# A change to a kernel

A Trainium2 kernel in raw Bass. Each change is traced through the code before it is run; then its result is given, and at the end why.

## The inputs

From the reference program:

~~~python
kernel_name = 'mk_lm_tower_d2_tok_ids1024_r4_85170c'
~~~

The reference program's inputs, by name, type and shape:

~~~text
x: int32 [8, 1024]
L0_tok_embed_table: float32 [64, 256]
L0_tok_conv_w: float32 [256, 256, 4]
L0_tok_conv_b: float32 [256]
L0_tok_norm_w: float32 [256]
L0_attn_conv_w: float32 [512, 256, 3]
L0_attn_conv_b: float32 [512]
L0_attn_in_w: float32 [512, 512]
L0_attn_in_b: float32 [512]
L0_attn_A_log: float32 [512, 16]
L0_attn_Dskip: float32 [512]
L0_attn_dt_w: float32 [512, 512]
L0_attn_dt_b: float32 [512]
L0_attn_Bp_w: float32 [16, 512]
L0_attn_Bp_b: float32 [16]
L0_attn_Cp_w: float32 [16, 512]
L0_attn_Cp_b: float32 [16]
L0_attn_out_w: float32 [256, 512]
L0_attn_out_b: float32 [256]
L0_ffn_gate_W: float32 [256, 4]
L0_ffn_gate_b: float32 [4]
L0_ffn_W1: float32 [4, 256, 256]
L0_ffn_b1: float32 [4, 256]
L0_ffn_g1: float32 [4, 256]
L0_ffn_be1: float32 [4, 256]
L0_ffn_W2: float32 [4, 256, 256]
L0_ffn_b2: float32 [4, 256]
L0_ffn_g2: float32 [4, 256]
L0_ffn_be2: float32 [4, 256]
L1_attn_W_qkv: float32 [256, 768]
L1_attn_W_o: float32 [256, 256]
L1_ffn_tile_sigs: float32 [8, 32]
L1_ffn_W: float32 [8, 256, 256]
L1_ffn_b: float32 [8, 256]
~~~

## The kernel

This version passes the check below. Parts that the changes do not touch are left out, as marked.

~~~python
from contextlib import ExitStack
import numpy as np
import concourse.bass as bass
from concourse import mybir
ALU = mybir.AluOpType
ACT = mybir.ActivationFunctionType
F32 = mybir.dt.float32
BF16 = mybir.dt.bfloat16
I32 = mybir.dt.int32
AX_X = mybir.AxisListType.X
P = 128
B = 8
S = 1024
D = 256
NT = S // P
DC = D // P
HALF = 512
NH = S // HALF
VOCAB = 64
TAPS = 4
E = 512
EC = E // P
NS = 16
K3 = 3
NE = 4
HEADS = 16
DH = 16
QUADS = HEADS // 4
TILES = 8
PDIM = 32
RMS_EPS = 1.1920929e-07
LN_EPS = 1e-05
MASKED = -1e30
class Signal:
    def __init__(self, sem, per_batch, start):
        self.sem, self.per_batch, self.start = sem, per_batch, start
    def at(self, b, n):
        return b * self.per_batch + (n + self.start)
class Chain:
    def __init__(self, eng, signal, base):
        self.eng, self.sem, self.base, self.n = eng, signal.sem, base, 0
    def step(self, ins):
        self.n += 1
        ins.then_inc(self.sem, 1)
    def settle(self):
        self.eng.wait_ge(self.sem, self.base + self.n)
MAX_GROUPS = [(i, c * HALF, min((i + 1) * P - c * HALF, HALF), (i * P) // HALF == c)
              for i in range(NT) for c in range(NH) if c * HALF < (i + 1) * P]
PROB_GROUPS = [(i, max(half * HALF, i * P), (half + 1) * HALF - max(half * HALF, i * P), i * P >= half * HALF)
               for half in range(NH) for i in range(NT) if i * P < (half + 1) * HALF]
def by_heads(groups, banks):
    units = []
    for group in groups:
        size = banks * (2 if group[2] <= HALF // 2 else 1)
        units += [(*group, tuple(range(j, j + size))) for j in range(0, 4, size)]
    return units
MAX_UNITS = by_heads(MAX_GROUPS, 1)
PROB_UNITS = by_heads(PROB_GROUPS, 2)
RAW = len(MAX_UNITS)
UNITS = len(PROB_UNITS)
HALF_UNITS = sum(t0 < HALF for i, t0, cols, diag, heads in PROB_UNITS)
FULL = [heads[-1] == 3 for i, t0, cols, diag, heads in PROB_UNITS]
SLOTS = 2
LAG = SLOTS
PROBS = 4
EARLY = 8
STACKS = 3
U_ORDER = [(0, 0), (1, 0), (0, 1), (1, 1)] + [(c, half) for c in range(2, EC) for half in range(NH)]
Q_PARTS = (0, 0, 1, 1, 0, 2)
K_PARTS = (0, 1, 0, 1, 2, 0)
STACK = DH * len(Q_PARTS)
SHIFT = 3
BIAS_ROWS = 96
TILES_IN_SCAN = EC * NS
RING = 4
LEAD = 2
POOL_STATES = ()
SCAN_TILES = [(k // NS, k % NS) for k in range(TILES_IN_SCAN)]
BY_POOL = [n in POOL_STATES for c, n in SCAN_TILES]
def made_before(k, by_pool):
    return sum(made == by_pool for made in BY_POOL[:k])
DVE_DRIVES = made_before(TILES_IN_SCAN, False)
POOL_DRIVES = made_before(TILES_IN_SCAN, True)
STEPS = NE * NT // 2
DT_BANKS = (2, 6, 4, 4)
SINGLE = 13
SOFTEN = (5, 6, 7, 8)
FINISH = (10, 12)
def decay_slot(k):
    return 0 if k < SINGLE else k % 2
def turn_plan(g):
    plan = []
    for n in range(UNITS + LAG):
        side = []
        if g + 1 < QUADS and EARLY + 2 * n < RAW:
            side += [("raw", g + 1, EARLY + 2 * n), ("raw", g + 1, EARLY + 2 * n + 1)]
        if g > 0 and n == 1:
            side.append(("y", g - 1, 1))
        if n == HALF_UNITS + LAG + 1:
            side.append(("y", g, 0))
        if g + 1 < QUADS and n == (RAW - EARLY) // 2 + 1:
            side.append(("rows", g + 1, 0))
        early = 2 * (n - (UNITS + LAG)) + EARLY
        if g + 2 < QUADS and early >= 0:
            side += [("raw", g + 2, early), ("raw", g + 2, early + 1)]
        plan.append(side)
    return plan
FIRST = [("raw", 0, k) for k in range(RAW)] + [("rows", 0, 0)] + [("raw", 1, k) for k in range(EARLY)]
PLANS = [turn_plan(g) for g in range(QUADS)]
LAST = [("y", QUADS - 1, 1)]
SIDE = {unit: k for k, unit in enumerate(FIRST + [u for plan in PLANS for side in plan for u in side] + LAST)}
assert len(SIDE) == QUADS * (RAW + 1 + NH)
def side_bank(at):
    return 4 + at % 4 if at < RAW else at % 2
def build(nc, a, out):
    with ExitStack() as ctx:
        def sb(name, shape, dt=F32):
            return ctx.enter_context(nc.sbuf_tensor(name, shape, dt))
        def signal(name, per_batch=0, start=0):
            return Signal(ctx.enter_context(nc.semaphore(name)), per_batch, start)
        ident = sb("ident", [P, P])
        ident_bf = sb("ident_bf", [P, P], BF16)
        mask_rows = sb("mask_rows", [P, P], BF16)
        mask_cols = sb("mask_cols", [P, P], BF16)
        ones_row = sb("ones_row", [1, P])
        ones_bf = sb("ones_bf", [BIAS_ROWS, P], BF16)
        vocab_col = sb("vocab_col", [P, 1])
        norm_w = sb("norm_w", [P, D])
        table = sb("table", [P, 3, 2, 2 * D], BF16)
        rms_eps = sb("rms_eps", [P, 1])
        ln_eps = sb("ln_eps", [P, 1])
        conv_in = sb("conv_in", [P, K3, DC, E])
        u_bias = sb("u_bias", [P, EC])
        in_b = sb("in_b", [P, EC])
        conv_b = sb("conv_b", [P, EC])
        dt_w = sb("dt_w", [P, EC, E])
        dt_b = sb("dt_b", [P, EC])
        bc_w = sb("bc_w", [P, EC, 2 * NS])
        bc_b = sb("bc_b", [2 * NS, 1])
        neg_a = sb("neg_a", [P, NS, EC])
        d_skip = sb("d_skip", [P, EC])
        out_w = sb("out_w", [P, EC, D])
        out_w_turned = sb("out_w_turned", [P, EC, D])
        skip_diag = sb("skip_diag", [P, EC, P // 2])
        pick_state = sb("pick_state", [3 * 2 * NS, 2 * NS, P], BF16)
        gate_w = sb("gate_w", [P, DC, NE])
        gate_b = sb("gate_b", [1, NE])
        bias = sb("bias", [BIAS_ROWS, 2 * NE + 1, D], BF16)
        g1 = sb("g1", [P, NE, DC])
        be1 = sb("be1", [P, NE, DC])
        g2 = sb("g2", [P, NE, D])
        be2 = sb("be2", [NE, D])
        w_o = sb("w_o", [P, DC, D])
        route = sb("route", [P, NT, TILES])
        route_b = sb("route_b", [P, NT, D])
        w_stream = sb("w_stream", [P, 8 * DC * D])
        w_moe = w_stream[:, :].rearrange("p (l e c n) -> p l e c n", l=2, e=NE, c=DC)
        w_route = w_stream[:, :].rearrange("p (t c n) -> p t c n", t=TILES, c=DC)
        w_v = sb("w_v", [P, DC, D])
        h = sb("h", [P, NT, D])
        xn = sb("xn", [P, NT, D])
        xT = sb("xT", [P, DC, S + 2])
        stats = sb("stats", [P, NT, 6])
        mv = sb("mv", [P, NT, 2])
        deviation = sb("deviation", [P, NT])
        rstd = sb("rstd", [P, NT])
        exp_bn = sb("exp_bn", [P, 2, 2, 2, 6])
        exp_mv = sb("exp_mv", [P, 2, 2, 2, 2])
        exp_dev = sb("exp_dev", [P, 2, 2, 2])
        exp_rstd = sb("exp_rstd", [P, 2, 2, 2])
        scores4 = sb("scores4", [P, NT, NE])
        top = sb("top", [P, NT])
        beats = sb("beats", [P, NT, NE, NE])
        rank = sb("rank", [P, NT, NE])
        gate = sb("gate", [P, NT, NE])
        neg_max = sb("neg_max", [P, NT, 4])
        max_parts = sb("max_parts", [P, NT, 4, SHIFT], BF16)
        den_rec = sb("den_rec", [P, NH, NT // NH, 4])
        part_max = sb("part_max", [P, NT, NH, 4])
        buf_u = sb("buf_u", [P, EC * S])
        buf_delta = sb("buf_delta", [P, EC * S])
        buf_du = sb("buf_du", [P, EC * S])
        buf_y = sb("buf_y", [P, EC * S])
        buf_decay = sb("buf_decay", [P, EC * S])
        buf_scan = sb("buf_scan", [P, 4 * S])
        conv_in_w = buf_decay[:, 0:EC * K3 * D].rearrange("p (e k n) -> p e k n", e=EC, k=K3)
# ... lines 187 to 244 left out
        c_dram = nc.dram_tensor("c_rows_dram", (NS, S), F32, kind="Internal").ap()
        qk_dram = nc.dram_tensor("qk_parts", (4, SHIFT, P, S), BF16, kind="Internal").ap()
        ps = ctx.enter_context(nc.psum_tensor("ps", [P, 8, HALF], F32))
        def heads_view(bank, cols, heads):
            if len(heads) == 2:
                return ps[:, bank:bank + 2, 0:cols]
            return ps[:, bank:bank + 2, :].rearrange("p r (h s) -> p (r h) s", h=2)[:, :, 0:cols]
        def raw_view(bank, cols, heads):
            return ps[:, bank, 0:len(heads) * (HALF // len(heads))]\
                .rearrange("p (h s) -> p h s", h=len(heads))[:, :, 0:cols]
        def probs_view(slot, cols, heads):
            if len(heads) == 2:
                return probs[:, slot, :, 0:cols]
            return probs[:, slot, :, :].rearrange("p r (h s) -> p (r h) s", h=2)[:, :, 0:cols]
# ... lines 259 to 261 left out
        def tile_bank(i):
            return ps[:, i // 2, (i % 2) * D:(i % 2 + 1) * D]
        def span(i):
            return slice(1 + i * P, 1 + (i + 1) * P)
# ... lines 266 to 290 left out
        dt_mm = signal("dt_mm", EC * NH)
        dt_pre = signal("dt_pre", EC * NH - NH)
        dt_abs = signal("dt_abs", NH + EC - 1)
        dt_relu = signal("dt_relu", NH + EC - 1)
# ... lines 295 to 300 left out
        bc_split = signal("bc_split", 1)
        b_rows_mm = signal("b_rows_mm", TILES_IN_SCAN)
        b_copied = signal("b_copied", POOL_DRIVES)
        c_saved = signal("c_saved", 16)
        c_in = [signal(f"c_in{r}", 16 * TILES_IN_SCAN // RING) for r in range(RING)]
        decay_ready = signal("decay_ready", TILES_IN_SCAN)
        drive_made = signal("drive_made", DVE_DRIVES)
        drive_pooled = signal("drive_pooled", POOL_DRIVES, start=2)
        scan_ready = signal("scan_ready", TILES_IN_SCAN, start=RING)
        read_out = signal("read_out", TILES_IN_SCAN, start=RING)
        y_added = signal("y_added", TILES_IN_SCAN, start=RING)
        y_out = signal("y_out", EC - 1 + NH)
        mix_mm = signal("mix_mm", NT // 2)
# ... lines 314 to 376 left out
        ALL_IN = 16 * len(loads)
        def wait_b_used(eng, b, k):
            if BY_POOL[k]:
                eng.wait_ge(b_copied.sem, b_copied.at(b, made_before(k + 1, True)))
            else:
                eng.wait_ge(drive_made.sem, drive_made.at(b, made_before(k + 1, False)))
        def alone(eng):
            eng.sem_inc(passed.sem, 1)
        passed = signal("passed")
        block = ctx.enter_context(nc.Block())
        @block.sync
        def _(sp):
# ... lines 389 to 392 left out
            def place_quad(b, g):
                for r, which in enumerate((Q_PARTS, K_PARTS)):
                    for m, t in enumerate(which):
                        src = qk_dram[2 * (g // 2) + r, t].rearrange("(q j d) s -> q d j s", q=2, j=4)[g % 2]
                        sp.dma_start(stack[g % STACKS][r][DH * m:DH * (m + 1), :, :], src).then_inc(placed[g].sem, 16)
            def place_rows(b, g):
                sp.wait_ge(side_read.sem, side_read.at(b, SIDE["rows", g, 0] + 1))
                for j in range(4):
                    sp.dma_start(stack[g % STACKS][0][STACK:STACK + SHIFT, j, :],
                                 max_rows[SHIFT * j:SHIFT * (j + 1), g % 2, :]).then_inc(rows_placed[g].sem, 16)
            def load_ids(b):
                for j in range(TAPS):
                    late = TAPS - 1 - j
                    half = slice((j % 2) * VOCAB, (j % 2 + 1) * VOCAB)
                    sp.dma_start(ids[half, j // 2, late:S],
                                 a["x"][b, 0:S - late].partition_broadcast(VOCAB)).then_inc(ids_in.sem, 16)
# ... lines 409 to 411 left out
            with sp.Fori(0, B) as b:
                sp.wait_ge(route_mm.sem, route_mm.at(b, 0))
                sp.dma_start(w_stream[:, :], a["w_moe"]).then_inc(moe_w_in.sem, 16)
                sp.wait_ge(read_out.sem, read_out.at(b, 0))
                alone(sp)
                sp.wait_ge(bc_split.sem, bc_split.at(b, 1))
                alone(sp)
                sp.dma_start(c_dram, bc_full[NS:2 * NS, :]).then_inc(c_saved.sem, 16)
                sp.wait_ge(c_saved.sem, c_saved.at(b, 16))
                alone(sp)
                for k, (c, n) in enumerate(SCAN_TILES):
                    sp.wait_ge(read_out.sem, read_out.at(b, k + 1 - RING))
                    alone(sp)
                    sp.dma_start(c_rows[:, k % RING, :], c_dram[n].partition_broadcast(P))\
                      .then_inc(c_in[k % RING].sem, 16)
# ... lines 427 to 462 left out
        def _(pool):
# ... lines 464 to 476 left out
            with pool.Fori(0, B) as b:
                def pool_drive(k):
                    at = made_before(k, True)
                    pool.wait_ge(b_copied.sem, b_copied.at(b, at + 1))
                    pool.wait_ge(scan_ready.sem, scan_ready.at(b, k + 1 - RING))
                    nc.gpsimd.tensor_tensor(drive[k % RING], du[:, SCAN_TILES[k][0], :], b_rows[:, at % 2, :],
                                            ALU.mult).then_inc(drive_pooled.sem, 1)
                def finish_delta(c, part):
                    if part == 0:
                        pool.wait_ge(sp_ln.sem, sp_ln.at(b, c + 1))
                        nc.gpsimd.tensor_tensor(delta[:, c, :], delta[:, c, :], du[:, c, :],
                                                ALU.add).then_inc(delta_ready.sem, 1)
                    else:
                        pool.wait_ge(delta_ready.sem, delta_ready.at(b, c + 1))
                        nc.gpsimd.tensor_tensor(du[:, c, :], delta[:, c, :], u[:, c, :],
                                                ALU.mult).then_inc(du_rest.sem, 1)
                for k, (c, n) in enumerate(SCAN_TILES):
                    if c + 1 < EC and n in FINISH:
                        finish_delta(c + 1, FINISH.index(n))
                    if k + LEAD < TILES_IN_SCAN and BY_POOL[k + LEAD]:
                        pool_drive(k + LEAD)
                    pool.wait_ge(c_in[k % RING].sem, c_in[k % RING].at(b, 16 * (k // RING + 1)))
                    pool.wait_ge(scan_ready.sem, scan_ready.at(b, k + 1))
                    nc.gpsimd.tensor_tensor(scan[:, k % RING, :], scan[:, k % RING, :], c_rows[:, k % RING, :],
                                            ALU.mult).then_inc(read_out.sem, 1)
                pool.wait_ge(mix_mm.sem, mix_mm.at(b, NT // 2))
                alone(pool)
                for r in range(2):
                    pool.memset(stack[r][1][STACK:STACK + SHIFT, :, :], 1.0).then_inc(att_set.sem, 1)
                    pool.wait_ge(att_set.sem, att_set.at(b, r + 1))
                    alone(pool)
                for s in range(STEPS):
                    e, p = s // (NT // 2), s % (NT // 2)
# ... lines 510 to 518 left out
                    pool.wait_ge(out_scaled.sem, out_scaled.at(b, s + 1))
                    nc.gpsimd.tensor_tensor(h[:, tiles, :], h[:, tiles, :], z2[:, s % 2, :, :],
                                            ALU.add).then_inc(out_added.sem, 1)
                pool.wait_ge(out_mm.sem, out_mm.at(b, STEPS))
                pool.wait_ge(out_added.sem, out_added.at(b, STEPS))
                alone(pool)
                pool.memset(v_ext[:, :, :], 1.0).then_inc(att_set.sem, 1)
                pool.wait_ge(att_set.sem, att_set.at(b, 3))
                for n in range(4):
                    pool.wait_ge(part_mid.sem, part_mid.at(b, n + 1))
                    if n >= 2:
                        pool.wait_ge(parts_out[n - 2].sem, parts_out[n - 2].at(b, 16))
                    nc.gpsimd.tensor_tensor(parts[:, n % 2, 2, :], plain[:, n % 2, :], parts[:, n % 2, 1, :],
                                            ALU.subtract).then_inc(part_low.sem, 1)
                for n in range(2, 4):
                    pool.wait_ge(parts_out[n].sem, parts_out[n].at(b, 16))
                alone(pool)
                pool.memset(stack[2][1][STACK:STACK + SHIFT, :, :], 1.0).then_inc(att_set.sem, 1)
                pool.wait_ge(qk_turned.sem, qk_turned.at(b, 8))
                pool.wait_ge(att_set.sem, att_set.at(b, 4))
                alone(pool)
                pool.memset(ids[:, :, 0:TAPS - 1], -1).then_inc(ids_clear.sem, 1)
        @block.scalar
        def _(act):
            act.wait_ge(weights_in.sem, ALL_IN)
            nc.scalar.activation(neg_a[:, :, :], a_log, ACT.Exp).then_inc(prep_act.sem, 1)
            nc.scalar.activation(sign_T, sigs_T, ACT.Sign).then_inc(prep_act.sem, 1)
            for n in range(K3 * DC):
                act.wait_ge(prep_mm.sem, n + 1)
                nc.scalar.activation(conv_in[:, n // DC, n % DC, :], ps[:, n % 4, :],
                                     ACT.Copy).then_inc(prep_act.sem, 1)
            def copy_turned(b, k, p):
                act.wait_ge(ln_turned.sem, ln_turned.at(b, k * 4 + p + 1))
                nc.scalar.activation(xT[:, :, 1 + 2 * P * p:1 + 2 * P * (p + 1)],
                                     ps[:, 6 + p % 2, :].rearrange("p (c s) -> p c s", c=DC),
                                     ACT.Copy).then_inc(xT_ready.sem, 1)
            def root(dst, src, scale, eps, done):
                nc.scalar.activation(dst, src, ACT.Sqrt, bias=eps[:, 0:1], scale=scale).then_inc(done.sem, 1)
            def norm_root(b, norm, p):
                tiles = slice(2 * p, 2 * p + 2)
                act.wait_ge(ln_stats.sem, ln_stats.at(b, norm * NT // 2 + p + 1))
                root(deviation[:, tiles], mv[:, tiles, 1], 1.0, ln_eps, ln_dev)
            def norm_and_turn(b, norm, k, begun=0):
                for kind, p in (("root", 0), ("root", 1), ("root", 2), ("copy", 0), ("root", 3), ("copy", 1),
                                ("copy", 2), ("copy", 3))[begun:]:
                    if kind == "root":
                        norm_root(b, norm, p)
                    else:
                        copy_turned(b, k, p)
            act.wait_ge(prep_dve.sem, PREP_DVE)
            with act.Fori(0, B) as b:
                for i in range(NT):
                    act.wait_ge(tok_sum.sem, tok_sum.at(b, i + 1))
                    nc.scalar.activation(squares[:, i, :], xn[:, i, :], ACT.Square,
                                         accum_out=square_sum[:, i:i + 1]).then_inc(tok_sq.sem, 1)
                    if i % 2:
                        act.wait_ge(tok_sq.sem, tok_sq.at(b, i + 1))
                        alone(act)
                        root(tok_rms[:, i - 1:i + 1], square_sum[:, i - 1:i + 1], 1.0 / D, rms_eps, tok_root)
                norm_and_turn(b, 0, 0)
                for n, (c, half) in enumerate(U_ORDER):
                    act.wait_ge(u_mm.sem, u_mm.at(b, n + 1))
                    nc.scalar.activation(u[:, c, half * HALF:(half + 1) * HALF], ps[:, n % 4, :], ACT.Silu,
                                         bias=u_bias[:, c:c + 1]).then_inc(u_ready.sem, 1)
                for half in range(NH):
                    cols = slice(half * HALF, (half + 1) * HALF)
                    act.wait_ge(dt_mm.sem, dt_mm.at(b, half + 1))
                    nc.scalar.activation(delta[:, 0, cols], ps[:, DT_BANKS[0] + half, :], ACT.Abs,
                                         bias=dt_b[:, 0:1]).then_inc(dt_abs.sem, 1)
                    act.wait_ge(dt_abs.sem, dt_abs.at(b, half + 1))
                    nc.scalar.activation(delta[:, 0, cols], delta[:, 0, cols], ACT.Exp,
                                         scale=-1.0).then_inc(sp_exp.sem, 1)
                def soften(c, part):
                    if part == 0:
                        act.wait_ge(dt_pre.sem, dt_pre.at(b, NH * c))
                        nc.scalar.activation(du[:, c, :], delta[:, c, :], ACT.Relu).then_inc(dt_relu.sem, 1)
                    elif part == 1:
                        act.wait_ge(dt_relu.sem, dt_relu.at(b, NH + c))
                        nc.scalar.activation(delta[:, c, :], delta[:, c, :], ACT.Abs).then_inc(dt_abs.sem, 1)
                    elif part == 2:
                        act.wait_ge(dt_abs.sem, dt_abs.at(b, NH + c))
                        nc.scalar.activation(delta[:, c, :], delta[:, c, :], ACT.Exp,
                                             scale=-1.0).then_inc(sp_exp.sem, 1)
                    else:
                        act.wait_ge(sp_exp.sem, sp_exp.at(b, NH + c))
                        nc.scalar.activation(delta[:, c, :], delta[:, c, :], ACT.Ln,
                                             bias=1.0).then_inc(sp_ln.sem, 1)
                def keep_step(c):
                    for half in range(NH):
                        act.wait_ge(dt_mm.sem, dt_mm.at(b, NH * c + half + 1))
                        nc.scalar.activation(delta[:, c, half * HALF:(half + 1) * HALF], ps[:, DT_BANKS[c] + half, :],
                                             ACT.Identity, bias=dt_b[:, c:c + 1]).then_inc(dt_pre.sem, 1)
                soften(0, 3)
                act.wait_ge(dt_relu.sem, dt_relu.at(b, NH))
                alone(act)
                def decay_of(k):
                    c, n = SCAN_TILES[k]
                    if n == 0:
                        act.wait_ge(delta_ready.sem, delta_ready.at(b, c + 1))
                        alone(act)
                    if k == SINGLE:
                        act.wait_ge(dt_pre.sem, dt_pre.at(b, NH * 3))
                        alone(act)
                    if k > 0:
                        act.wait_ge(scan_ready.sem, scan_ready.at(b, k if k < SINGLE else k - 1))
                    nc.scalar.activation(decay[decay_slot(k)], delta[:, c, :], ACT.Exp,
                                         scale=neg_a[:, n, c:c + 1]).then_inc(decay_ready.sem, 1)
                def copy_b(k):
                    at = made_before(k, True)
                    act.wait_ge(b_rows_mm.sem, b_rows_mm.at(b, k + 1))
                    act.wait_ge(drive_pooled.sem, drive_pooled.at(b, at - 1))
                    nc.scalar.activation(b_rows[:, at % 2, :], b_bank, ACT.Copy).then_inc(b_copied.sem, 1)
                decay_of(0)
                keep_step(1)
                decay_of(1)
                def complete_y(c):
                    act.wait_ge(y_added.sem, y_added.at(b, NS * (c + 1)))
                    nc.scalar.activation(y[:, c, :], y_bank, ACT.Copy).then_inc(y_out.sem, 1)
                for k, (c, n) in enumerate(SCAN_TILES):
                    if k == SINGLE // 2 - 1:
                        keep_step(2)
                    if k + LEAD == SINGLE:
                        keep_step(3)
                    if k + LEAD < TILES_IN_SCAN:
                        decay_of(k + LEAD)
                    if c > 0 and n == 0:
                        complete_y(c - 1)
                    if c + 1 < EC and n in SOFTEN:
                        soften(c + 1, SOFTEN.index(n))
                act.wait_ge(y_added.sem, y_added.at(b, TILES_IN_SCAN))
                for half in range(NH):
                    nc.scalar.activation(y[:, EC - 1, half * HALF:(half + 1) * HALF], ps[:, 6 + half, :],
                                         ACT.Copy).then_inc(y_out.sem, 1)
                norm_and_turn(b, 1, 1)
                for k in range(STEPS + 2):
                    if k < STEPS:
                        act.wait_ge(hid_stats.sem, hid_stats.at(b, k + 1))
                        root(exp_dev[:, 0, k % 2, :], exp_mv[:, 0, k % 2, :, 1], 1.0, ln_eps, hid_dev)
                    if k >= 2:
                        s = k - 2
                        act.wait_ge(out_stats.sem, out_stats.at(b, s + 1))
                        root(exp_dev[:, 1, s % 2, :], exp_mv[:, 1, s % 2, :, 1], 1.0, ln_eps, out_dev)
                    if 1 <= k <= STEPS:
                        s = k - 1
                        e = s // (NT // 2)
                        act.wait_ge(hid_turned.sem, hid_turned.at(b, s + 1))
                        if s >= 2:
                            act.wait_ge(out_mm.sem, out_mm.at(b, s - 1))
                        alone(act)
                        for c in range(DC):
                            last = nc.scalar.activation(hid_T[:, s % 2, c, :], ps[:, 6 + s % 2, c * 2 * P:(c + 1) * 2 * P],
                                                        ACT.Relu, bias=be1[:, e, c:c + 1], scale=g1[:, e, c:c + 1])
                        last.then_inc(hid_ready.sem, 1)
                    if k == 1:
                        act.wait_ge(gate_shift.sem, gate_shift.at(b, 1))
                        nc.scalar.activation(gate[:, :, :], gate[:, :, :], ACT.Exp).then_inc(gate_exp.sem, 1)
                    if k == 2:
                        act.wait_ge(gate_turned.sem, gate_turned.at(b, 1))
                        nc.scalar.activation(gate_T, ps[0:NE, 4:6, :].rearrange("p r s -> p (r s)"),
                                             ACT.Copy).then_inc(gate_T_ready.sem, 1)
                    if k >= STEPS:
                        norm_root(b, 2, k - STEPS)
                norm_and_turn(b, 2, 2, begun=2)
                for n in range(4):
                    act.wait_ge(qk_sum.sem, qk_sum.at(b, n + 1))
                    if n >= 2:
                        act.wait_ge(parts_out[n - 2].sem, parts_out[n - 2].at(b, 16))
                    nc.scalar.activation(parts[:, n % 2, 0, :], plain[:, n % 2, :], ACT.Copy)\
                        .then_inc(part_high.sem, 1)
                    act.wait_ge(part_rest.sem, part_rest.at(b, n + 1))
                    nc.scalar.activation(parts[:, n % 2, 1, :], plain[:, n % 2, :], ACT.Copy)\
                        .then_inc(part_mid.sem, 1)
                act.wait_ge(part_low.sem, part_low.at(b, 4))
                for g in range(QUADS):
                    for k, (i, t0, cols, diag, heads) in enumerate(PROB_UNITS):
                        n = g * UNITS + k
                        act.wait_ge(score_mm.sem, score_mm.at(b, n + 1))
                        if n >= PROBS:
                            act.wait_ge(pv_done.sem, pv_done.at(b, n + 1 - PROBS))
                        nc.scalar.activation(probs_view(n % PROBS, cols, heads),
                                             heads_view(2 + 2 * (n % SLOTS), cols, heads),
                                             ACT.Exp, scale=float(DH) ** -0.5).then_inc(prob_ready.sem, 1)
                        if k + 1 in (HALF_UNITS + 2, UNITS):
                            done = int(k + 1 == UNITS)
                            act.wait_ge(pv_done.sem, pv_done.at(b, g * UNITS + (UNITS if done else HALF_UNITS)))
                            if g > 0:
                                act.wait_ge(side_mm.sem, side_mm.at(b, SIDE["y", g - 1, done] + 1))
                            nc.scalar.activation(y_sum[:, done, :], ps[:, 6 + done, :],
                                                 ACT.Copy).then_inc(y_copied.sem, 1)
                for p in range(NT // 2):
                    copy_turned(b, 3, p)
                norm_and_turn(b, 3, 4)
        @block.tensor
        def _(pe):
            mm = nc.tensor.matmul
            pe.wait_ge(weights_in.sem, ALL_IN)
            pe.wait_ge(preset.sem, 8)
            for n in range(K3 * DC):
                k, c = n // DC, n % DC
                if n >= 4:
                    pe.wait_ge(prep_act.sem, 2 + n - 3)
                for e in range(EC):
                    last = mm(ps[:, n % 4, :], conv_in_w[:, e, k, c * P:(c + 1) * P], in_w[:, e, :],
                              start=(e == 0), stop=(e == EC - 1))
                last.then_inc(prep_mm.sem, 1)
            for f in range(EC):
                for e in range(EC):
                    last = mm(ps[:, 6, f:f + 1], in_w[:, e, f * P:(f + 1) * P], conv_b[:, e:e + 1],
                              start=(e == 0), stop=(e == EC - 1))
            last.then_inc(prep_mm.sem, 1)
            for j in range(TAPS):
                for c in range(DC):
                    last = mm(ps[(j % 2) * VOCAB:(j % 2 + 1) * VOCAB, 4 + j // 2, :], emb_T[:, c, :],
                              tok_w[:, c, j, :], start=(c == 0), stop=(c == DC - 1))
            last.then_inc(prep_mm.sem, 1)
            pe.wait_ge(prep_act.sem, 2)
            for i in range(NT):
                last = mm(ps[:, 7, i * TILES:(i + 1) * TILES], pe_full[:, i * P:(i + 1) * P], sign_T,
                          start=True, stop=True)
            last.then_inc(prep_mm.sem, 1)
            pe.wait_ge(prep_dve.sem, PREP_ROUTE)
            pe.wait_ge(prep_act.sem, 2 + K3 * DC)
# ... lines 741 to 749 left out
            def turn(b, k, norm, pairs=range(NT // 2)):
                for p in pairs:
                    if norm is not None:
                        pe.wait_ge(ln_norm.sem, ln_norm.at(b, norm * NT + 2 * p + 2))
                    if p >= 2:
                        pe.wait_ge(xT_ready.sem, xT_ready.at(b, k * 4 + p - 1))
                    for c in range(DC):
                        for r in range(2):
                            last = nc.tensor.transpose(ps[:, 6 + p % 2, (2 * c + r) * P:(2 * c + r + 1) * P],
                                                       xn[:, 2 * p + r, c * P:(c + 1) * P], ident[:, :])
                    last.then_inc(ln_turned.sem, 1)
            with pe.Fori(0, B) as b:
                pe.wait_ge(routed.sem, routed.at(b, -1))
                alone(pe)
                pe.wait_ge(onehot_done.sem, onehot_done.at(b, 2))
                for i in range(NT):
                    if i >= 2:
                        pe.wait_ge(tok_rot.sem, tok_rot.at(b, i - 1))
                    n = 0
                    for c in range(2):
                        for part in range(3):
                            last = mm(ps[:, i % 2, :], onehot[:, c, i * P:(i + 1) * P], table[:, part, c, :],
                                      start=(n == 0), stop=(n == 5))
                            n += 1
                    last.then_inc(tok_mm.sem, 1)
                turn(b, 0, 0, pairs=range(3))
                pe.wait_ge(xT_ready.sem, xT_ready.at(b, 3))
                alone(pe)
                for n, (f, half) in enumerate(U_ORDER):
                    if n == 2:
                        pe.wait_ge(xT_ready.sem, xT_ready.at(b, 4))
                    if n == 1:
                        turn(b, 0, 0, pairs=(3,))
                    if n >= 4:
                        pe.wait_ge(u_ready.sem, u_ready.at(b, n - 3))
                    for m in range(K3 * DC):
                        k, c = m // DC, m % DC
                        last = mm(ps[:, n % 4, :], conv_in[:, k, c, f * P:(f + 1) * P],
                                  xT[:, c, half * HALF + k:half * HALF + k + HALF],
                                  start=(m == 0), stop=(m == K3 * DC - 1))
                    last.then_inc(u_mm.sem, 1)
                for half in range(NH):
                    pe.wait_ge(u_ready.sem, u_ready.at(b, EC * NH - 1 + half))
                    for e in range(EC):
                        last = mm(ps[0:2 * NS, 4 + half, :], bc_w[:, e, :],
                                  u[:, e, half * HALF:(half + 1) * HALF], start=(e == 0), stop=(e == EC - 1))
                last.then_inc(bc_mm.sem, 1)
                def project_step(f, half, chunks=range(EC)):
                    for e in chunks:
                        last = mm(ps[:, DT_BANKS[f] + half, :], dt_w[:, e, f * P:(f + 1) * P],
                                  u[:, e, half * HALF:(half + 1) * HALF], start=(e == 0), stop=(e == EC - 1))
                    if e == EC - 1:
                        last.then_inc(dt_mm.sem, 1)
                def state_rows(k):
                    if k > 0:
                        wait_b_used(pe, b, k - 1)
                    for half in range(NH):
                        last = mm(ps[:, half, :], pick_state[:, SCAN_TILES[k][1], :],
                                  bc_parts[:, half * HALF:(half + 1) * HALF], start=True, stop=True)
                    last.then_inc(b_rows_mm.sem, 1)
                def add_quarters(weights, values, start, stop):
                    for half in range(NH):
                        for r in range(2):
                            rows = slice(64 * r, 64 * r + 64)
                            at = 64 * ((r + half) % 2)
                            last = mm(ps[at:at + 64, 6 + half, :], weights(rows),
                                      values[rows, half * HALF:(half + 1) * HALF], start=start, stop=stop)
                    return last
                def add_share(k):
                    c, n = SCAN_TILES[k]
                    if n == 0 and c > 0:
                        pe.wait_ge(y_out.sem, y_out.at(b, c))
                    if n == 0:
                        alone(pe)
                        add_quarters(lambda rows: skip_diag[rows, c, :], u[:, c, :], True, False)
                    pe.wait_ge(read_out.sem, read_out.at(b, k + 1))
                    alone(pe)
                    add_quarters(lambda rows: ident[rows, rows], scan[:, k % RING, :], False, n == NS - 1).then_inc(y_added.sem, 1)
                def mix_bias(pairs):
                    for p in pairs:
                        mm(ps[:, p, :], ones_bf[:, :],
                           bias[:, 2 * NE, :].unsqueeze(1).to_broadcast([BIAS_ROWS, 2, D]), start=True, stop=False)
                def mix(e, tiles):
                    for i in tiles:
                        last = mm(tile_bank(i), y[:, e, i * P:(i + 1) * P],
                                  (out_w if i < NT // NH else out_w_turned)[:, e, :], start=False,
                                  stop=(e == EC - 1 and i % 2 == 1))
                        if e == EC - 1 and i % 2:
                            last.then_inc(mix_mm.sem, 1)
                project_step(0, 0)
                project_step(0, 1)
                project_step(1, 0)
                pe.wait_ge(bc_split.sem, bc_split.at(b, 1))
                alone(pe)
                state_rows(0)
                project_step(1, 1)
                state_rows(1)
                state_rows(2)
                pe.wait_ge(dt_pre.sem, dt_pre.at(b, NH))
                alone(pe)
                for k in range(TILES_IN_SCAN):
                    if k + LEAD + 1 < TILES_IN_SCAN:
                        state_rows(k + LEAD + 1)
                    if k > 0:
                        add_share(k - 1)
                    for c, first in ((2, 1), (3, SINGLE // 2)):
                        if first <= k < first + 4:
                            part = k - first
                            if part == 0 and c == 3:
                                pe.wait_ge(dt_pre.sem, dt_pre.at(b, NH * 2))
                                alone(pe)
                            project_step(c, part // 2, range(2 * (part % 2), 2 * (part % 2) + 2))
                    if k == TILES_IN_SCAN - 2:
                        wait_b_used(pe, b, TILES_IN_SCAN - 1)
                        pe.wait_ge(y_out.sem, y_out.at(b, EC - 1))
                        alone(pe)
                        mix_bias(range(2))
                        for e in range(EC - 1):
                            mix(e, range(NT // 2))
                        pe.wait_ge(scan_ready.sem, scan_ready.at(b, TILES_IN_SCAN - 1))
                        alone(pe)
                        mix_bias(range(2, 4))
                        for e in range(EC - 1):
                            mix(e, range(NT // 2, NT))
                add_share(TILES_IN_SCAN - 1)
                for half in range(NH):
                    pe.wait_ge(y_out.sem, y_out.at(b, EC + half))
                    mix(EC - 1, range(half * NT // NH, (half + 1) * NT // NH))
                turn(b, 1, 1)
                pe.wait_ge(moe_w_in.sem, moe_w_in.at(b, 16))
                for k in range(STEPS + 2):
                    if k < STEPS:
                        e, p = k // (NT // 2), k % (NT // 2)
                        if e == 0:
                            pe.wait_ge(xT_ready.sem, xT_ready.at(b, 4 + p + 1))
                        if k >= 2:
                            pe.wait_ge(hid_norm.sem, hid_norm.at(b, k - 1))
                        mm(ps[:, k % 2, :], ones_bf[:, :], bias[:, e, :].unsqueeze(1).to_broadcast([BIAS_ROWS, 2, D]),
                           start=True, stop=False)
                        for r in range(2):
                            for c in range(DC):
                                last = mm(ps[:, k % 2, r * D:(r + 1) * D], xT[:, c, span(2 * p + r)],
                                          w_moe[:, 0, e, c, :], start=False, stop=(r == 1 and c == DC - 1))
                        last.then_inc(hid_mm.sem, 1)
                    if k == 1:
                        pe.wait_ge(xT_ready.sem, xT_ready.at(b, 8))
                        for i in range(NT):
                            for c in range(DC):
                                mm(ps[:, 4, i * NE:(i + 1) * NE], xT[:, c, span(i)], gate_w[:, c, :],
                                   start=(c == 0), stop=False)
                            last = mm(ps[:, 4, i * NE:(i + 1) * NE], ones_row[:, :], gate_b[:, :],
                                      start=False, stop=True)
                        last.then_inc(gate_mm.sem, 1)
                    if k >= 2:
                        s = k - 2
                        e = s // (NT // 2)
                        pe.wait_ge(hid_ready.sem, hid_ready.at(b, s + 1))
                        if s >= 2:
                            pe.wait_ge(out_norm.sem, out_norm.at(b, s - 1))
                        mm(ps[:, 2 + s % 2, :], ones_bf[:, :],
                           bias[:, NE + e, :].unsqueeze(1).to_broadcast([BIAS_ROWS, 2, D]), start=True, stop=False)
                        for r in range(2):
                            for c in range(DC):
                                last = mm(ps[:, 2 + s % 2, r * D:(r + 1) * D], hid_T[:, s % 2, c, r * P:(r + 1) * P],
                                          w_moe[:, 1, e, c, :], start=False, stop=(r == 1 and c == DC - 1))
                        last.then_inc(out_mm.sem, 1)
                    if 1 <= k <= STEPS:
                        s = k - 1
                        pe.wait_ge(hid_norm.sem, hid_norm.at(b, s + 1))
                        if s >= 2:
                            pe.wait_ge(hid_ready.sem, hid_ready.at(b, s - 1))
                        for c in range(DC):
                            for r in range(2):
                                last = nc.tensor.transpose(ps[:, 6 + s % 2, (2 * c + r) * P:(2 * c + r + 1) * P],
                                                           z1[:, s % 2, r, c * P:(c + 1) * P], ident[:, :])
                        last.then_inc(hid_turned.sem, 1)
                    if k == 2:
                        pe.wait_ge(gate_ready.sem, gate_ready.at(b, 1))
                        for i in range(NT):
                            last = nc.tensor.transpose(ps[0:NE, 4 + i // 4, (i % 4) * P:(i % 4 + 1) * P],
                                                       gate[:, i, :], ident[:, :])
                        last.then_inc(gate_turned.sem, 1)
                    if 3 <= k < 3 + NT // 2:
                        p = k - 3
                        pe.wait_ge(gate_T_ready.sem, gate_T_ready.at(b, 1))
                        if p >= 2:
                            pe.wait_ge(be_added.sem, be_added.at(b, p - 1))
                        for r in range(2):
                            last = mm(ps[:, 4 + p % 2, r * D:(r + 1) * D],
                                      gate_T[:, (2 * p + r) * P:(2 * p + r + 1) * P], be2[:, :], start=True, stop=True)
                        last.then_inc(be_mm.sem, 1)
                turn(b, 2, 2, pairs=range(2))
                pe.wait_ge(att_in.sem, att_in.at(b, 48))
                pe.wait_ge(xT_ready.sem, xT_ready.at(b, 10))
                alone(pe)
                def project(n, bank, before):
                    if before:
                        pe.wait_ge(qk_turned.sem, qk_turned.at(b, before))
                    for half, swap in ((0, 0), (0, 1), (1, 0), (1, 1)):
                        if n == 0 and half == 1 and swap == 0:
                            turn(b, 2, 2, pairs=range(2, 4))
                            pe.wait_ge(xT_ready.sem, xT_ready.at(b, 12))
                        for c in range(DC):
                            last = mm(ps[:, bank + 2 * swap + half, :], w_qk[:, c, 2 * n + swap, :],
                                      xT[:, c, 1 + half * HALF:1 + (half + 1) * HALF],
                                      start=(c == 0), stop=(c == DC - 1))
                    last.then_inc(qk_mm.sem, 1)
# ... lines 957 to 1051 left out
                pe.wait_ge(route_w_in.sem, route_w_in.at(b, 16))
                alone(pe)
                with pe.Fori(0, TILES // 2) as m:
                    for k in range(2):
# ... lines 1056 to 1062 left out
        def _(dve):
# ... lines 1064 to 1134 left out
            def layer_norm(b, k, prepare):
                for p in range(NT // 2 + 1):
                    layer_norm_phase(b, k, prepare, p)
            all_h = h[:, :, :].rearrange("p i n -> p (i n)")
            def match_words(b):
                dve.wait_ge(ids_in.sem, ids_in.at(b, 16 * TAPS))
                for c in range(2):
                    ts(onehot[:, c, :], ids[:, c, :], vocab_col[:, 0:1], None, ALU.is_equal)\
                        .then_inc(onehot_done.sem, 1)
            match_words(0)
            with dve.Fori(0, B) as b:
# ... lines 1146 to 1152 left out
                dve.wait_ge(stored.sem, stored.at(b, 0))
                alone(dve)
                def scale_tokens(p):
                    tiles = slice(2 * p, 2 * p + 2)
                    dve.wait_ge(tok_root.sem, tok_root.at(b, p + 1))
                    nc.vector.reciprocal(tok_scale[:, tiles], tok_rms[:, tiles]).then_inc(tok_rec.sem, 1)
                    dve.wait_ge(tok_rec.sem, tok_rec.at(b, p + 1))
                    for i in (2 * p, 2 * p + 1):
                        nc.vector.scalar_tensor_tensor(h[:, i, :], xn[:, i, :], tok_scale[:, i:i + 1], norm_w[:, :],
                                                       ALU.mult, ALU.mult)
# ... lines 1163 to 1185 left out
                dve.wait_ge(du_ready.sem, du_ready.at(b, 1))
                alone(dve)
                def make_drive(k):
                    c, n = SCAN_TILES[k]
                    if n == 0 and c > 0:
                        dve.wait_ge(du_rest.sem, du_rest.at(b, c))
                        alone(dve)
                    dve.wait_ge(b_rows_mm.sem, b_rows_mm.at(b, k + 1))
                    dve.wait_ge(scan_ready.sem, scan_ready.at(b, k + 1 - RING))
                    tt(drive[k % RING], du[:, SCAN_TILES[k][0], :], b_bank, ALU.mult).then_inc(drive_made.sem, 1)
                make_drive(0)
                for k, (c, n) in enumerate(SCAN_TILES):
                    if k == 1:
                        make_drive(1)
                        make_drive(2)
                    if k > 0 and k + LEAD < TILES_IN_SCAN:
                        make_drive(k + LEAD)
                    dve.wait_ge(y_added.sem, y_added.at(b, k + 1 - RING))
                    dve.wait_ge(decay_ready.sem, decay_ready.at(b, k + 1))
# ... lines 1205 to 1210 left out
                def add_product(made):
                    def add(p):
                        dve.wait_ge(made.sem, made.at(b, p + 1))
                        tt(all_h[:, p * HALF:(p + 1) * HALF], all_h[:, p * HALF:(p + 1) * HALF], ps[:, p, :], ALU.add)
                    return add
                layer_norm(b, 1, add_product(mix_mm))
                def statistics(layer, s, made, done):
                    dve.wait_ge(made.sem, made.at(b, s + 1))
                    for r in range(2):
                        nc.vector.bn_stats(exp_bn[:, layer, s % 2, r, :],
                                           ps[:, 2 * layer + s % 2, r * D:(r + 1) * D])
                    dve.drain()
                    for r in range(2):
                        last = nc.vector.bn_aggr(exp_mv[:, layer, s % 2, r, :], exp_bn[:, layer, s % 2, r, :])
                    last.then_inc(done.sem, 1)
                def normalise(layer, s, dst, done):
                    for r in range(2):
                        last = ts(dst[:, s % 2, r, :], ps[:, 2 * layer + s % 2, r * D:(r + 1) * D],
                                  exp_mv[:, layer, s % 2, r, 0:1], exp_rstd[:, layer, s % 2, r:r + 1],
                                  ALU.subtract, ALU.mult)
                    last.then_inc(done.sem, 1)
# ... lines 1232 to 1286 left out
                def last_added(p):
                    dve.wait_ge(out_added.sem, out_added.at(b, STEPS - NT // 2 + p + 1))
                    alone(dve)
                for k in range(2, STEPS + 2):
                    expert_stage(k)
# ... lines 1292 to 1383 left out
PREP_MM = K3 * DC + 5
PREP_ROUTE = 4 + 2 * EC + 2 * TILES
PREP_DVE = PREP_ROUTE + 19
def constants():
    f32 = np.float32
    def bf16_bits(x):
        return (np.ascontiguousarray(x, f32).view(np.uint32) >> 16).astype(np.uint16)
# ... lines 1391 to 1401 left out
    both = np.concatenate([np.cos(emb), np.sin(emb) * sign], axis=1).astype(f32)
# ... lines 1403 to 1408 left out
    c["c_head_rot"] = np.tile(rows, (P // DH, 1, 1))
# ... lines 1410 to 1421 left out
    def chunks(w):
        return w.reshape(-1, P, w.shape[1]).transpose(1, 0, 2)
    def column(v):
        return v.reshape(-1, P).T
    swap = np.arange(D) ^ 1
    both = np.concatenate([np.arange(D), swap])
# ... lines 1428 to 1465 left out
def kernel(**inputs):
    import concourse.bacc as bacc
    from concourse.bass_utils import run_bass_kernel_spmd
    arrays = layouts({k: np.asarray(v) for k, v in inputs.items()})
    arrays.update(constants())
    nc = bacc.Bacc("TRN2", target_bir_lowering=False, num_devices=1)
    aps = {k: nc.dram_tensor(f"in_{k}", v.shape, mybir.dt.from_np(v.dtype), kind="ExternalInput").ap()
           for k, v in arrays.items()}
    out = nc.dram_tensor("out_h", (B, S, D), F32, kind="ExternalOutput").ap()
    build(nc, aps, out)
    r = run_bass_kernel_spmd(nc, [{f"in_{k}": v for k, v in arrays.items()}], core_ids=[0])
    return r.results[0]["out_h"]
~~~

## The check

Each version is built for the chip and then run in the instruction-level simulator with its race detector on. The run must end, and the outputs must be finite and agree with the reference within bounds. A version can fail by a data race, a semaphore race, a deadlock, NaN or inf, wrong values, a read of memory that it has not written, or a refusal by the build. The simulator fills memory that was never written with NaN and refuses most reads of bytes that still belong to an earlier tile. The race detector takes semaphore waits and drains, with what follows from them, as order. Queue order serves between TensorE's matmuls and transposes, except in the row-tile case below; on another engine it does not order a compute instruction's write after an earlier compute instruction's read, whatever the distance. It also counts as data races, when nothing orders them, two engines on one PSUM bank and 32-partition quadrant, reads included; two matmuls from different row tiles of one tiling mode into one bank and quadrant; and two Pool instructions in which different Q7 cores both read or both write the same 16 partitions, the cores being counted from each operand's start partition. A wait on an engine's compute instruction covers its earlier compute instructions. Most reads of SBUF or PSUM bytes last written under another tensor's name are refused, padding included.

## Change 1, to the kernel above

~~~diff
--- before.py
+++ after.py
@@ -83,7 +83,8 @@
 POOL_DRIVES = made_before(TILES_IN_SCAN, True)
 STEPS = NE * NT // 2
 DT_BANKS = (2, 6, 4, 4)
-SINGLE = 13
+SINGLE = TILES_IN_SCAN
+STEPS_KEPT = (5, 11)
 SOFTEN = (5, 6, 7, 8)
 FINISH = (10, 12)
 def decay_slot(k):
@@ -616,9 +617,6 @@
                     if n == 0:
                         act.wait_ge(delta_ready.sem, delta_ready.at(b, c + 1))
                         alone(act)
-                    if k == SINGLE:
-                        act.wait_ge(dt_pre.sem, dt_pre.at(b, NH * 3))
-                        alone(act)
                     if k > 0:
                         act.wait_ge(scan_ready.sem, scan_ready.at(b, k if k < SINGLE else k - 1))
                     nc.scalar.activation(decay[decay_slot(k)], delta[:, c, :], ACT.Exp,
@@ -635,9 +633,9 @@
                     act.wait_ge(y_added.sem, y_added.at(b, NS * (c + 1)))
                     nc.scalar.activation(y[:, c, :], y_bank, ACT.Copy).then_inc(y_out.sem, 1)
                 for k, (c, n) in enumerate(SCAN_TILES):
-                    if k == SINGLE // 2 - 1:
+                    if k == STEPS_KEPT[0]:
                         keep_step(2)
-                    if k + LEAD == SINGLE:
+                    if k == STEPS_KEPT[1]:
                         keep_step(3)
                     if k + LEAD < TILES_IN_SCAN:
                         decay_of(k + LEAD)
@@ -852,7 +850,7 @@
                         state_rows(k + LEAD + 1)
                     if k > 0:
                         add_share(k - 1)
-                    for c, first in ((2, 1), (3, SINGLE // 2)):
+                    for c, first in ((2, 1), (3, 6)):
                         if first <= k < first + 4:
                             part = k - first
                             if part == 0 and c == 3:
~~~

### Trace

1. Hunks in order.
 - Constants: `SINGLE` goes from 13 to `TILES_IN_SCAN` = EC*NS = 64, and `STEPS_KEPT = (5, 11)` is new. `decay_slot(k)` reads `SINGLE`.
 - `decay_of`: the `k == SINGLE` block, with a wait on `dt_pre` at NH*3 and an `alone(act)`, is removed.
 - ACT loop: the trips of `keep_step(2)` and `keep_step(3)` now come from `STEPS_KEPT`. They read banks 4 and 5 and increment `dt_pre`.
 - PE loop: the first trip of chunk 3's `project_step` is the literal 6. It writes banks 4 and 5.

2. Literals. The old `SINGLE // 2 - 1` is 13//2-1 = 5, the old `k + LEAD == SINGLE` gives k = 11, and the old `SINGLE // 2` is 6. All three positions are unchanged. Had they followed the new `SINGLE` they would have moved to 31, 62 and 32, so the literals keep the schedule. No fault here.

3. Slots. `return 0 if k < SINGLE else k % 2` now gives 0 for every k in 0..63. Before, k = 13 used slot 1, 14 slot 0, 62 slot 0 and 63 slot 1. The definition of `decay` and DVE's scan instruction are left out. The question is where slot 0 lies.
 - Before `decay_of(0)`, ACT waits `dt_relu.at(b, NH)`, and its own `Abs` of chunk 0 reads `DT_BANKS[0] + half`, banks 2 and 3. That is the drain of banks 2 and 3.
 - The old wait at `k == SINGLE`, for `dt_pre` at 6, comes exactly when chunk 3 has been drained from banks 4 and 5, before the first write to slot 1.
 - Banks 0 and 1 hold the `state_rows` output, and 6 and 7 the `add_quarters` sums.
 The printed waits therefore place slot 0 in banks 2 and 3 and slot 1 in banks 4 and 5.

4. Does the single slot protect itself? `decay_of(k)` waits `scan_ready.at(b, k)` = 64b + k + 4, that is, scans 0..k-1 finished.
 - k = 1: target 5 in batch 0, scan 0 done.
 - k = 30: target 34, scan 29 done.
 - k = 63: target 67, scan 62 done.
 Every rewrite follows the scan that read the slot. The condition `k < SINGLE` is now always true, so the weaker `k - 1` is never taken. Closed by that wait.

5. Does the stronger wait deadlock? At trip k ACT issues `decay_of(k + 2)`, which needs scan k+1. That scan needs `decay_ready` at k+2, incremented by `decay_of(k+1)` one trip earlier, or before the loop for k = 0. `make_drive(k + LEAD)` at DVE's trip k waits for scan k-2, which is earlier on DVE. No cycle appears in the printed lines.

6. Does anything lose order with the removed `dt_pre` wait? Slot 1 is no longer written, so the drain of banks 4 and 5 needs no guard for it. `soften(3, 0)` has its own wait on `dt_pre.at(b, 6)`, and PE's chunk 3 waits `dt_pre` at 4 before overwriting banks 4 and 5. The removal is harmless.

7. Who else writes banks 2 and 3 during the scan? At PE trip k = 62: `pe.wait_ge(scan_ready.sem, scan_ready.at(b, TILES_IN_SCAN - 1))`, then `mix_bias(range(2, 4))`, which writes `ps[:, p, :]` for p = 2, 3 with `start=True`, then `mix` of tiles 4..7, whose `tile_bank(i)` is again banks 2 and 3. The target is 64b + 63 + 4: scans 0..62 done, scan 63 not covered.
 - Before the change the last user of slot 0 was scan 62, and tile 63 lay in slot 1, so this target was exact.
 - Now `decay_of(63)` writes slot 0 after the same value, 64b + 67, and DVE's scan 63 reads it later.

8. Does another line order PE against tile 63? `wait_b_used(pe, b, 63)` waits for `drive_made` of tile 63. DVE issues `make_drive(63)` at its trip 61, before scan 62, so it says nothing of scan 63. `y_out` at EC-1 = 3 concerns chunk 2. `add_share(63)`, whose `read_out` wait does follow scan 63, is issued after the loop, so after the mix. ACT's `decay_of(63)` has only the `scan_ready` wait and no wait on PE. Hence ACT's write, and DVE's read, of banks 2 and 3 are unordered with PE's matmuls on all quadrants. The Trainium skill's PSUM page says two engines on one bank and quadrant at once is an error, not an arbitration.

9. Weighing. The fault is met in the first batch at tile 63: a PSUM race between ACT and PE, then DVE and PE. Damaged decay values or mixing sums would follow from it, but the detector counts the unordered pair itself. The only dependence is the unprinted placement of `decay`, which the waits of steps 3 and 7 both indicate. The forecast is a data race.

Verdict before the run: it fails with a data race (chance of passing: 6 in 100).

### Result

The version failed with a data race.

~~~text
PsumBankConflict: PSUM bank conflict (core 0): PE WRITE(ps) and the earlier Activation WRITE(ps) both use PSUM bank 2, partitions 0-31, and nothing orders them: the earlier instruction is Activation instruction #126 and engine PE is only synchronized with Activation instructions through #125.
Prior Instruction I-1625 : ACT Activation wait:S[scan_ready]>=R[Activation_tmp_1622] out=[dt.float32@ps_set+1024:[[4096, 128], [1, 1024]]] in=[dt.float32@buf_delta_set+3072:[[4096, 128], [1, 1024]], 0, dt.float32@neg_a_set+63:[[64, 128], [1, 1]], 0] func=ActivationFunctionType.Exp  update:S[decay_ready]++1
Current Instruction I-3417 :  PE Matmult out=[dt.float32@ps_set+1024:[[4096, 128], [1, 512]]] in=[dt.bfloat16@bias_set+2048:[[2304, 96], [0, 2], [1, 256]], dt.bfloat16@ones_bf_set:[[128, 96], [1, 128]]] start_tensor_calc=True stop_tensor_calc=False tile_size=(128, 128) tile_position=(0, 0) 
~~~

## Trying a fix

Steps 7 and 8 found this. The Activation write at `ps_set+1024` with `neg_a_set+63` and `buf_delta_set+3072` is `decay_of(63)`; the PE write is `mix_bias(range(2, 4))` on bank 2. Its `TILES_IN_SCAN - 1` target omits scan 63. The wait must cover scan 63, keeping one slot.

~~~diff
--- before.py
+++ after.py
@@ -865,5 +865,5 @@
                         for e in range(EC - 1):
                             mix(e, range(NT // 2))
-                        pe.wait_ge(scan_ready.sem, scan_ready.at(b, TILES_IN_SCAN - 1))
+                        pe.wait_ge(scan_ready.sem, scan_ready.at(b, TILES_IN_SCAN))
                         alone(pe)
                         mix_bias(range(2, 4))
~~~

The target becomes 64b + 68, so scan 63 and, through `decay_ready`, `decay_of(63)` precede the mix. The new risk is deadlock. Scan 63 needs shares 0..59 in `y_added`; PE has issued share 61 before this wait. `state_rows(63)` was issued at trip 60, and `decay_of(63)` needs only scan 62. No cycle appears. The next increment belongs to the next batch. The left-out scan lines, likely indexed by `decay_slot`, leave a small doubt. Chance of passing: 91 in 100.

The patched version passed the check.

The run confirms that the raised target orders the bank 2 and 3 matmuls after scan 63 without deadlock; the patched version was not run on a chip. The patch cures the fault and keeps slot 0 for all 64 tiles. It gives up the overlap of scan 63 with `mix_bias(range(2, 4))` and the `mix` of tiles 4..7. The forecast's remark on `decay_slot` guesses at left-out scan lines. The try rests on those lines too: the scan instruction and its increment of `scan_ready` are among them, and are known here only from the printed waits.

## Why change 1 failed

The rule that decides the case is that two engines on one PSUM bank and quadrant need an order between them. It is in the check's description and in the Trainium skill's PSUM page.

In the original kernel tile 63 used slot 1 (63 % 2), so slot 0 was last read by scan 62 and the target `TILES_IN_SCAN - 1` sufficed.

A chip could give wrong results: that page gives `PSUM_COLLISION` with bad data for overlapping accesses, and even without overlap decays or mix sums can be overwritten, depending on which engine comes first. No chip run is shown.

The trace in hindsight. Step 7 decided it, and it holds: the old target leaves scan 63 uncovered. Step 8 rightly found no other ordering line. Step 5's finding of no cycle also holds in the run of the patched version, where PE waits for one scan more.

Step 3 inferred the slots from printed waits because the definition of `decay` is left out; the message confirms slot 0 as starting at bank 2. No run gives an address for slot 1.

The later DVE and PE pair of steps 8 and 9 was not reported, since the run stopped at the ACT and PE pair. The raised target orders that pair too, because scan 63 itself raises `scan_ready`.

To carry over. When a change gives PSUM banks a later last user, recheck how those banks are handed to another engine: that wait's target, or some other order, must cover the new last user.
